# A change to a kernel

A Trainium2 kernel in raw Bass. Each change is traced through the code before it is run; then its result is given, and at the end why.

## The inputs

The reference program's inputs, by name, type and shape:

~~~text
x: float32 [8, 56, 56, 256]
L0_conv_qkv_w: float32 [768, 256]
L0_conv_qkv_b: float32 [768]
L0_conv_lepe_w: float32 [256, 1, 3, 3]
L0_conv_lepe_b: float32 [256]
L0_conv_out_w: float32 [256, 256]
L0_conv_out_b: float32 [256]
L1_conv_wg: float32 [3, 3, 256]
L1_conv_wg1: float32 [3, 3, 256]
L1_conv_g_gamma: float32 [256]
L1_conv_g_beta: float32 [256]
L1_conv_g_mean: float32 [256]
L1_conv_g_var: float32 [256]
L1_conv_g1_gamma: float32 [256]
L1_conv_g1_beta: float32 [256]
L1_conv_g1_mean: float32 [256]
L1_conv_g1_var: float32 [256]
L1_conv_out_gamma: float32 [256]
L1_conv_out_beta: float32 [256]
L1_conv_out_mean: float32 [256]
L1_conv_out_var: float32 [256]
L2_conv_w_qkv: float32 [256, 768]
L2_conv_b_qkv: float32 [768]
L2_conv_w_g1: float32 [256, 64]
L2_conv_b_g1: float32 [64]
L2_conv_w_g2: float32 [64, 2]
L2_conv_b_g2: float32 [2]
L2_conv_dw_kernel: float32 [3, 3, 1, 256]
L2_conv_dw_bias: float32 [256]
L2_conv_w_proj: float32 [256, 256]
L2_conv_b_proj: float32 [256]
L3_conv_w: float32 [3, 3, 256, 256]
~~~

## The kernel

This version passes the check below. Parts that the changes do not touch are left out, as marked.

~~~python
from contextlib import ExitStack
import numpy as np
import concourse.bass as bass
from concourse import mybir
ALU = mybir.AluOpType
ACT = mybir.ActivationFunctionType
AX = mybir.AxisListType
F32 = mybir.dt.float32
BF16 = mybir.dt.bfloat16
F16 = mybir.dt.float16
U32 = mybir.dt.uint32
SP, POOL = mybir.EngineType.SP, mybir.EngineType.Pool
P = 128
H = W = 56
C = 256
N = H * W
PW = W + 2
PN = (H + 2) * PW
TAPS = 9
CHUNK = 448
CHUNKS = N // CHUNK
TOK = 112
R0, S0 = 7, 8
REG0, TOK0 = R0 * R0, S0 * S0
TOPK = 4
HD = 32
TILES = 4
KEYS0 = TOPK * TOK0
KEPT = KEYS0 // 8
VS = 4
LAPS = (REG0 - 1) // (2 * VS)
TAP_PARTS = (range(0, 3), range(3, 5), range(5, 7), range(7, 9))
REMOVED = -1.0e30
SCALE0 = float(C) ** -0.5
R2, S2 = 8, 7
REG2, TOK2 = R2 * R2, S2 * S2
KEYS2 = TOPK * TOK2
HK2 = 2 * TOK2
SCALE2 = float(C // 8) ** -0.5
VW2 = 64
VOFF2 = 16
DT = 0.2
STEPS = 5
BN_EPS = 0.001
ROWS1 = 14
CH1 = H // ROWS1
E1 = ROWS1 * W
class Stage:
    def __init__(self, sem, per, credit=0):
        self.sem, self.per, self.credit = sem, per, credit
    def at(self, img, k):
        return self.sem, img * self.per + (k + self.credit)
def build_blocks(nc, x, w0_qkv, b0_qkv, w0_lepe, b0_lepe, w0_out, b0_out,
                 w1_g, w1_g1, bn1,
                 w2_qkv, b2_qkv, w2_g1, b2_g1, w2_g2, b2_g2, w2_dw, b2_dw, w2_proj, b2_proj,
                 w3, mats, posd, out, LAYERS=4):
    B = x.shape[0]
    with ExitStack() as ctx:
        stages = []
        def sb(name, shape, dt=F32):
            return ctx.enter_context(nc.sbuf_tensor(name, shape, dt))
        def dram(name, shape, dt=F32):
            return nc.dram_tensor(name, shape, dt, kind="Internal").ap()
        def stage(name, per, credit=0):
            stages.append(Stage(ctx.enter_context(nc.semaphore(name)), per, credit))
            return stages[-1]
        q_dram = dram("q_dram", [P, REG0, 2, TOK0])
        k_dram = dram("k_dram", [P, REG0, 2, TOK0])
        v_dram = dram("v_dram", [REG0, TOK0, C])
        q2_dram = dram("q2_dram", [P, REG2, 2, TOK2])
        k2_dram = dram("k2_dram", [P, REG2, 2, TOK2])
        v2_dram = dram("v2_dram", [REG2, TOK2, C])
        idx0_dram = dram("idx0_dram", [REG0, TOPK], U32)
        idx2_dram = dram("idx2_dram", [REG2, TOPK], U32)
        gw_dram = dram("gw_dram", [REG2, TOPK])
        bank = ctx.enter_context(nc.psum_tensor("bank", [P, 8, 512], F32))
        res = sb("res", [P, 2, N])
        xnp = sb("xnp", [P, 2, H + 2, PW])
        vpad = sb("vpad", [P, 2 * PN + 2 * E1])
        att = sb("att", [P, 2, N])
        w0t = sb("w0t", [P, 2, 3, 2, P])
        o0t = sb("o0t", [P, 2, 2, P])
        w2s = sb("w2s", [P, 2, 3 * C])
        p2s = sb("p2s", [P, 2, C])
        diag = sb("diag", [P, TAPS, 2, P])
        mat = sb("mat", [P, 6, P])
        w3s = sb("w3s", [P, TAPS, 2, C], BF16)
        wg1s = sb("wg1s", [P, 2, REG2])
        wg2s = sb("wg2s", [REG2, 4])
        bg2s = sb("bg2s", [1, 2 + REG2])
        posd_s = sb("posd_s", [REG2, 3, REG2])
        diag_g1 = sb("diag_g1", [P, TAPS, 2, P])
        bias0 = sb("bias0", [P, 3, 2])
        bias2 = sb("bias2", [P, 3, 2])
# ... lines 95 to 106 left out
        SC = 13056
        scratch = sb("scratch", [P, SC])
        ident = mat[:, 0, :]
# ... lines 110 to 112 left out
        def carve(n, **shape):
            assert top[0] + n <= SC, (top[0], n)
            v = scratch[:, top[0]:top[0] + n]
            top[0] += n
            return v
# ... lines 118 to 147 left out
        osb = carve(TILES * HD).rearrange("p (j d) -> p j d", j=TILES)
# ... lines 149 to 180 left out
        def v2_view(a, shift):
            o = a * V2A + VOFF2 + shift
            return vpad[:, o:o + REG2 * VW2].rearrange("p (w y x) -> p w y x", y=8, x=8)
        VP0 = vpad[:, 0:2 * PN].rearrange("p (a y x) -> p a y x", a=2, y=H + 2)
        passed = ctx.enter_context(nc.semaphore("passed"))
# ... lines 186 to 221 left out
        NR = (R0, R2)
# ... lines 223 to 225 left out
        v_padded = [stage(f"v_padded{l}", NR[l], 1) for l in range(2)]
        v_turned = [stage(f"v_turned{l}", 4 * NR[l], 1) for l in range(2)]
        vtk_evac = [stage(f"vtk_evac{l}", 4 * NR[l], 4) for l in range(2)]
# ... lines 229 to 239 left out
        NT = REG0 * TILES
        scored = stage("scored", NT)
        s_copied = stage("s_copied", NT, 4)
        topk_step = ctx.enter_context(nc.semaphore("topk_step"))
# ... lines 244 to 249 left out
        o_norm = stage("o_norm", REG0, 1)
        o_turned = stage("o_turned", REG0, 1)
        o_evac = stage("o_evac", REG0, 1)
        lepe_mm = stage("lepe_mm", 2 * R0)
        lepe_evac = stage("lepe_evac", 2 * R0, 1)
# ... lines 255 to 285 left out
        diag_made = [stage(f"diag_made{k}", 1) for k in range(4)]
# ... lines 287 to 295 left out
        BLK = (S0 * S0 * R0, S2 * S2 * R2)
        SS, RR = (S0, S2), (R0, R2)
        def region_view(img3, l, row):
            s = SS[l]
            return img3[:, bass.ds(row * s, s), :].rearrange("p y (w x) -> p w y x", x=s)
        CREDITS = [st for st in stages if st.credit]
        CONSTS = 16 * (7 + 9 + 10)
        block = ctx.enter_context(nc.Block())
        def sp_project(sp, img, l):
            R, T = RR[l], (TOK0, TOK2)[l]
            qd, kd, vd = ((q_dram, k_dram, v_dram), (q2_dram, k2_dram, v2_dram))[l]
            with sp.Fori(0, R) as i:
                sp.wait_ge(*qk_evac_a[l].at(img, 3 * i + 3))
                sp.sem_inc(passed, 1)
                sp.wait_ge(*qkv_evac_v[l].at(img, 3 * i + 1))
                sp.dma_start(qd[:, bass.ds(i * R, R)], qks[l][:, 0]).then_inc(qk_out[l].sem, 16)
                sp.dma_start(kd[:, bass.ds(i * R, R)], qks[l][:, 1]).then_inc(qk_out[l].sem, 16)
                sp.wait_ge(*vtk_evac[l].at(img, 4 * i + 4))
                sp.dma_start(vd[bass.ds(i * R, R)].rearrange("w t c -> t w c"), vtk[0:T, 0:R]).then_inc(v_out[l].sem, 16)
            idd = (idx0_dram, idx2_dram)[l]
            sp.wait_ge(*idx_found[l].at(img, 1))
# ... lines 317 to 322 left out
        def numbers(engine, at, n, limit):
            return nc.values_load_multi_w_load_instructions(idx_row[0:1, bass.ds(at, n)], engines=(engine,), min_val=0, max_val=limit - 1)[1]
        def sp_gather0(sp, img):
            def gather(r, s, v, wait, wait_v):
                ids = numbers(SP, r * TOPK, TOPK, REG0)
                if wait:
                    sp.wait_ge(*scored.at(img, (r - 1) * TILES))
                sp.dma_start(qg[:, s], q_dram[:, bass.ds(r, 1)].rearrange("p r a t -> p (r a) t")).then_inc(kq_in[s].sem, 16)
                for t in range(TOPK):
                    sp.dma_start(kg[:, s, t], k_dram[:, bass.ds(ids[t], 1)].rearrange("p r a t -> p (r a) t")).then_inc(kq_in[s].sem, 16)
                if wait_v:
                    sp.wait_ge(*pv_done.at(img, r - VS + 1))
                for t in range(TOPK):
                    sp.dma_start(vg[64 * (t % 2):64 * (t % 2) + 64, v, t // 2], v_dram[bass.ds(ids[t], 1)].rearrange("r t c -> (r t) c")).then_inc(v_in[v].sem, 16)
            sp.sem_inc(passed, 1)
            for r in range(VS):
# ... lines 339 to 343 left out
        def sp_gather2(sp, img):
# ... lines 345 to 350 left out
            def gather(u, s, wait):
                sp.sem_inc(passed, 1)
                ids = numbers(SP, 2 * u * TOPK, 2 * TOPK, REG2)
                if wait:
                    sp.wait_ge(*scored2.at(img, u - 1))
                sp.dma_start(q2g[:, s, :, :, 0:TOK2].rearrange("p i a t -> p (i a) t"), q2_dram[:, bass.ds(2 * u, 2)].rearrange("p r a t -> p (r a) t")).then_inc(kq2_in[s].sem, 16)
                for i in range(2):
                    for t in range(TOPK):
                        sp.dma_start(k2g[:, s, i, t], k2_dram[:, bass.ds(ids[i * TOPK + t], 1)].rearrange("p r a t -> p (r a) t")).then_inc(kq2_in[s].sem, 16)
            gather(0, 0, False)
            gather(1, 1, False)
# ... lines 362 to 364 left out
        def pool_gather2(pool, img):
            def gather(u, s, wait):
                ids = numbers(POOL, 2 * u * TOPK, 2 * TOPK, REG2)
                if wait:
                    pool.wait_ge(*pv2_done.at(img, u - VS + 1))
                for i in range(2):
                    for t in range(TOPK):
                        pool.dma_start(v2g[TOK2 * (t % 2):TOK2 * (t % 2) + TOK2, s, i, t // 2],
                                     v2_dram[bass.ds(ids[i * TOPK + t], 1)].rearrange("r t c -> (r t) c")).then_inc(v2_in[s].sem, 16)
            pool.wait_ge(*v_out[1].at(img, 16 * R2))
            pool.wait_ge(*idx_in[1].at(img, 16))
# ... lines 376 to 381 left out
        def sp_store(sp, img):
            for g in range(CHUNKS):
                s = g % 2
                sp.wait_ge(*y_evac.at(img, 2 * g + 2))
                sp.dma_start(out[img, 8 * g:8 * g + 8].rearrange("(k y) x c -> (y x) k c", k=4), tok[0:TOK, s]).then_inc(y_out[s].sem, 16)
            sp.wait_ge(*y_out[0].at(img, 64))
            sp.sem_inc(passed, 1)
            sp.wait_ge(*y_out[1].at(img, 48))
            sp.sem_inc(passed, 1)
        def pe_gn(pe, img, n):
            pe.wait_ge(*gn_ms.at(img, n + 1))
            pe.matmul(bank[:, 7, 0:4], lhsT=mat[:, 1, :], rhs=ms[:, :, :].rearrange("p q s -> p (q s)"), start=True, stop=True).then_inc(gn_grp.sem, 1)
            pe.wait_ge(*xn_a.at(img, n + 1))
            pe.wait_ge(*xn_v.at(img, n + 1))
        def weight(l, q, kind, a):
            return w0t[:, q, kind, a, :] if l == 0 else w2s[:, q, kind * C + a * P:kind * C + (a + 1) * P]
        def pe_project(pe, img, l):
            R, T, n = RR[l], (TOK0, TOK2)[l], BLK[l]
            pe.wait_ge(*pooled[l].at(img, 1))
            for kind in range(2):
# ... lines 402 to 410 left out
            if l == 1:
# ... lines 412 to 414 left out
                pe.wait_ge(*hid_relu.at(img, 1))
                pe.sem_inc(passed, 1)
                pe.matmul(bank[0:REG2, 4, 0:2], lhsT=hid[0:REG2, :], rhs=wg2s[:, 0:2], start=True, stop=False)
                pe.matmul(bank[0:REG2, 4, 0:2], lhsT=bg2s[:, 2:2 + REG2], rhs=bg2s[:, 0:2], start=False, stop=True).then_inc(gate_mm.sem, 1)
                pe.wait_ge(*gwt_done.at(img, 1))
                pe.sem_inc(passed, 1)
            pe.wait_ge(*idx_found[l].at(img, 1))
            pe.sem_inc(passed, 1)
            with pe.Fori(0, R) as i:
                for kind in range(3):
                    for a in range(2):
                        m = 2 * kind + a
                        if m < 3:
                            pe.wait_ge(*qk_evac_a[l].at(img, 3 * i + m - 2))
                        else:
                            pe.wait_ge(*qkv_evac_v[l].at(img, 3 * i + m - 5))
                        for q in range(2):
                            mm = pe.matmul(bank[:, m, 0:n], lhsT=weight(l, q, kind, a),
                                           rhs=region_view(xnp[:, q, 1:H + 1, 1:W + 1], l, i), start=q == 0, stop=q == 1)
                        mm.then_inc(qkv_mm[l].sem, 1)
                pe.wait_ge(*qkv_evac_v[l].at(img, 3 * i + 3))
                for u in range(4):
                    pe.wait_ge(*vtk_evac[l].at(img, 4 * i + u - 1))
                    pe.sem_inc(passed, 1)
                    for w in range(2 * u, min(2 * u + 2, R)):
                        for a in range(2):
                            t = pe.transpose(bank[0:T, 6 + u % 2, (w % 2) * C + a * P:(w % 2) * C + (a + 1) * P],
                                             vrow[:, a, w * T:(w + 1) * T], ident)
                    t.then_inc(v_turned[l].sem, 1)
        def pe_attend0(pe, img):
            def score(r, s, j):
                pe.wait_ge(*s_copied.at(img, r * TILES + j - 3))
                for a in range(2):
                    m = pe.matmul(bank[64 * a:64 * a + 64, j, 0:KEYS0], lhsT=qg[32 * j:32 * j + 32, s, a, :],
                                  rhs=kg[32 * j:32 * j + 32, s, :, a, :], start=True, stop=True)
                m.then_inc(scored.sem, 1)
            def turn(r, j):
                pe.wait_ge(*kept.at(img, r * TILES + j + 1))
                pe.wait_ge(*pt_evac.at(img, r * TILES + j))
                for c in range(2):
                    t = pe.transpose(bank[:, 4, c * P:(c + 1) * P], ee[:, j, c * P:(c + 1) * P], ident)
                t.then_inc(p_turned.sem, 1)
            def values(r, s, v, j):
                pe.wait_ge(*pt_evac.at(img, r * TILES + j + 1))
                if j == 0:
                    pe.wait_ge(*o_norm.at(img, r))
                for a in range(2):
                    for c in range(2):
                        m = pe.matmul(bank[64 * a:64 * a + 64, 6, j * HD:(j + 1) * HD],
                                      lhsT=pt[:, j % 2, c, a * 64:a * 64 + 64],
                                      rhs=vg[:, v, c, a * P + 32 * j:a * P + 32 * j + HD], start=c == 0, stop=c == 1)
                if j == TILES - 1:
                    m.then_inc(pv_done.sem, 1)
            def turn_out(r):
                pe.wait_ge(*o_norm.at(img, r + 1))
                pe.wait_ge(*lepe_evac.at(img, 2 * (r // R0) + 2))
                pe.wait_ge(*o_evac.at(img, r))
                pe.sem_inc(passed, 1)
                pe.matmul(bank[:, 5, 0:2 * TOK0], lhsT=ident, rhs=att[:, :, bass.ds(r * TOK0, TOK0)], start=True, stop=False)
                pe.matmul(bank[:, 5, 0:2 * TOK0], lhsT=osb[:, :, :].rearrange("p j d -> p (j d)"), rhs=ident, start=False, stop=True).then_inc(o_turned.sem, 1)
            def lepe(row, a, taps, wait=True):
                if taps[0] == 0:
                    pe.wait_ge(*lepe_evac.at(img, 2 * row + a))
                for t in taps:
                    m = pe.matmul(bank[:, 7, 0:BLK[0]], lhsT=diag[:, t, a, :], rhs=region_view(VP0[:, a, t // 3:t // 3 + H, t % 3:t % 3 + W], 0, row),
                                  start=t == 0, stop=t == TAPS - 1)
                if taps[-1] == TAPS - 1:
                    m.then_inc(lepe_mm.sem, 1)
            def region(r, v, nth_next, nth, first=False, last=False, ahead=None):
                s = v % 2
                if not first:
                    values(r - 1, 1 - s, (v - 1) % VS, TILES - 1)
                if not last:
                    pe.wait_ge(*kq_in[1 - s].at(img, 80 * nth_next))
                    for j in range(TILES):
                        score(r + 1, 1 - s, j)
                for j in range(TILES):
                    if ahead:
                        lepe(*ahead, TAP_PARTS[j])
                    turn(r, j)
                    if j > 0:
                        if j == 1:
                            pe.wait_ge(*v_in[v].at(img, 64 * nth))
                        values(r, s, v, j - 1)
                if not first:
                    turn_out(r - 1)
            def lap(i, last=False):
                for n in range(1, 2 * VS + 1):
                    region(2 * VS * i + n, n % VS, VS * i + (n + 1) // 2 + 1, 2 * i + n // VS + 1, last=last and n == 2 * VS,
                           ahead=(i + 1, n - 1) if n <= 2 else None)
            pe.wait_ge(*kq_in[0].at(img, 80))
            for j in range(TILES):
                score(0, 0, j)
            pe.wait_ge(*diag_made[0].at(img, 1))
            pe.wait_ge(*v_padded[0].at(img, R0))
            lepe(0, 0, range(TAPS))
            region(0, 0, 1, 1, first=True, ahead=(0, 1))
            with pe.Fori(0, LAPS - 1) as i:
                lap(i)
            lap(LAPS - 1, last=True)
            values(REG0 - 1, 0, 0, TILES - 1)
            turn_out(REG0 - 1)
        def pe_output(pe, img, l):
            R, n = RR[l], BLK[l]
            pe.wait_ge(*(o_evac.at(img, REG0) if l == 0 else out2_evac.at(img, NP2)))
            pe.sem_inc(passed, 1)
            with pe.Fori(0, R) as i:
                for q in range(2):
                    pe.wait_ge(*om_evac[l].at(img, 2 * i + q - 1))
                    for a in range(2):
                        lhs = o0t[:, a, q, :] if l == 0 else p2s[:, a, q::2]
                        m = pe.matmul(bank[:, 2 + q, 0:n], lhsT=lhs, rhs=att[:, a, bass.ds(i * n, n)], start=a == 0, stop=a == 1)
                    m.then_inc(om_mm[l].sem, 1)
        def pe_layer1(pe, img):
            def conv(i, which, q):
                d, done = ((diag, g_mm), (diag_g1, g1_mm))[which]
                for h in range(2):
                    for t in range(TAPS):
                        m = pe.matmul(bank[:, 2 * q + h, 0:E1 // 2], lhsT=d[:, t, q, :],
                                      rhs=xnp[:, q, bass.ds(i * ROWS1 + h * (ROWS1 // 2) + t // 3, ROWS1 // 2), t % 3:t % 3 + W],
                                      start=t == 0, stop=t == TAPS - 1)
                m.then_inc(done.sem, 1)
            def piece(i, n):
                if n == 2:
                    pe.wait_ge(*ax_evac.at(img, 2 * i + 2))
                conv(i, n // 2, n % 2)
            def shift(src, first, second):
                for h in range(2):
                    e = slice(h * (E1 // 2), (h + 1) * (E1 // 2))
                    pe.matmul(bank[:, 4 + h, 0:E1 // 2], lhsT=mat[:, first, :], rhs=src[:, 1, e], start=True, stop=True)
                    m = pe.matmul(bank[:, 6 + h, 0:E1 // 2], lhsT=mat[:, second, :], rhs=src[:, 0, e], start=True, stop=True)
                return m
            def chunk(i, ahead):
                pe.wait_ge(*ay_evac.at(img, 2 * i + 2))
                shift(ay1, 4, 5).then_inc(e_diff.sem, 1)
                pe.wait_ge(*h_set.at(img, i + 1))
                for k in range(STEPS):
                    if k > 0:
                        pe.wait_ge(*h_ready.at(img, STEPS * i + k))
                    shift((hA, hB)[k % 2], 2, 3).then_inc(shifted.sem, 1)
                    if ahead and k < 4:
                        piece(i + 1, k)
            pe.wait_ge(*diag_made[2].at(img, 1))
            for n in range(4):
                piece(0, n)
            with pe.Fori(0, CH1 - 1) as i:
                chunk(i, True)
            chunk(CH1 - 1, False)
        def pe_attend2(pe, img):
            def score(u, s, nth):
                pe.wait_ge(*kq2_in[s].at(img, 144 * nth))
                pe.wait_ge(*logit2.at(img, u - 1))
                for i in range(2):
                    for a in range(2):
                        m = pe.matmul(bank[64 * i:64 * i + 64, s, 0:KEYS2], lhsT=q2g[:, s, i, a, :], rhs=k2g[:, s, i, :, a, :], start=a == 0, stop=a == 1)
                m.then_inc(scored2.sem, 1)
            def pair(u, v, ahead, nth_v):
                s = v % 2
                if ahead is not None:
                    score(u + 1, 1 - s, ahead)
                pe.wait_ge(*out2_evac.at(img, u - 1))
                for a in range(2):
                    for t in range(TAPS):
                        pe.matmul(bank[:, 4 + s, 2 * a * TOK2:2 * (a + 1) * TOK2], lhsT=diag[:, t, a, :],
                                  rhs=v2_view(a, (t // 3 - 1) * 8 + t % 3 - 1)[:, bass.ds(2 * u, 2), 0:S2, 0:S2], start=a == 0 and t == 0, stop=False)
                pe.wait_ge(*weighted2.at(img, u + 1))
                pe.wait_ge(*pt2_evac.at(img, u - 1))
                for c in range(2):
                    t = pe.transpose(bank[0:HK2, 2 + s, c * P:(c + 1) * P], w2p[:, s, c * HK2:(c + 1) * HK2], ident)
                t.then_inc(turned2.sem, 1)
                pe.wait_ge(*v2_in[v].at(img, 128 * nth_v))
                pe.wait_ge(*pt2_evac.at(img, u + 1))
                pe.sem_inc(passed, 1)
                for a in range(2):
                    for i in range(2):
                        for c in range(2):
                            m = pe.matmul(bank[:, 4 + s, (2 * a + i) * TOK2:(2 * a + i + 1) * TOK2], lhsT=v2g[0:HK2, v, i, c, a * P:(a + 1) * P],
                                          rhs=pt2[0:HK2, s, c, 64 * i:64 * i + TOK2], start=False, stop=(a, i, c) == (1, 1, 1))
                m.then_inc(pv2_done.sem, 1)
            pe.wait_ge(*diag_made[3].at(img, 1))
            pe.wait_ge(*v_padded[1].at(img, R2))
            pe.sem_inc(passed, 1)
            score(0, 0, 1)
# ... lines 598 to 607 left out
            def chunk(g, b):
                pe.wait_ge(*c3_added.at(img, 2 * g - 2))
                n = 0
                for k in (2, 1, 0):
                    for t in range(TAPS):
                        for q in range(2):
                            for o in range(2):
                                m = pe.matmul(bank[:, b + o, 0:CHUNK], lhsT=w3s[:, t, q, o::2],
                                              rhs=parts[k][:, q, bass.ds(8 * g + t // 3, 8), t % 3:t % 3 + W], start=n == 0, stop=n == 6 * TAPS - 1)
                            n += 1
                m.then_inc(c3_mm.sem, 1)
# ... lines 619 to 622 left out
        def pe_store(pe, img):
            pe.wait_ge(*res_done.at(img, LAYERS))
            for g in range(CHUNKS):
                for k2 in range(2):
                    b = 4 + (2 * g + k2) % 4
                    if g >= 2:
                        pe.wait_ge(*y_evac.at(img, 2 * g + k2 - 3))
                    for k in range(2):
                        for q in range(2):
                            o = g * CHUNK + (2 * k2 + k) * TOK
                            t = pe.transpose(bank[0:TOK, b, k * C + q * P:k * C + (q + 1) * P], res[:, q, o:o + TOK], ident)
                    t.then_inc(y_turned.sem, 1)
        def act_gn(act, img, n):
            act.wait_ge(*gn_var.at(img, n + 1))
            act.activation(gm[:, 2:3], gm[:, 1:2], ACT.Sqrt).then_inc(gn_sqrt.sem, 1)
            act.wait_ge(*gn_coef.at(img, n + 1))
            act.activation(xnp[:, 1, 1:H + 1, 1:W + 1], res[:, 1, :].rearrange("p (y x) -> p y x", x=W), ACT.Identity,
                           bias=gm[:, 4:5], scale=gm[:, 3:4]).then_inc(xn_a.sem, 1)
        def act_project(act, img, l):
# ... lines 642 to 645 left out
            with act.Fori(0, R) as i:
# ... lines 647 to 653 left out
                for u in range(4):
# ... lines 655 to 658 left out
                    act.activation(vtk[0:T, 2 * u:w1], bank[0:T, 6 + u % 2, 0:(w1 - 2 * u) * C].rearrange("p (w c) -> p w c", c=C),
                                   ACT.Copy).then_inc(vtk_evac[l].sem, 1)
        def act_gate(act, img):
            act.wait_ge(*hid_mm.at(img, 1))
            act.activation(hid[0:REG2, :], bank[0:REG2, 5, 0:REG2], ACT.Relu, bias=wg2s[:, 2:3]).then_inc(hid_relu.sem, 1)
            act.wait_ge(*gate_neg.at(img, 1))
            act.activation(sig[0:REG2, 2:4], sig[0:REG2, 2:4], ACT.Exp).then_inc(gate_exp.sem, 1)
            act.wait_ge(*gate_one.at(img, 1))
            act.activation(sig[0:REG2, 2:4], sig[0:REG2, 2:4], ACT.Ln).then_inc(gate_ln.sem, 1)
            act.wait_ge(*dist_done.at(img, 1))
            act.activation(gauss[0:REG2, :], gauss[0:REG2, :], ACT.Exp, scale=-0.5, accum_out=gsum[0:REG2, 0:1]).then_inc(gauss_exp.sem, 1)
        def act_attend2(act, img):
            def exp(u, s):
                act.wait_ge(*logit2.at(img, u + 1))
                act.wait_ge(*weighted2.at(img, u - 1))
                act.activation(e2[:, s], lg2[:, s], ACT.Exp, bias=max2[:, s:s + 1], scale=SCALE2, accum_out=z2[:, s:s + 1]).then_inc(exped2.sem, 1)
            def pair(u, s, last=False):
                if not last:
                    exp(u + 1, 1 - s)
                act.wait_ge(*turned2.at(img, u + 1))
                act.activation(pt2[0:HK2, s], bank[0:HK2, 2 + s, 0:2 * P].rearrange("p (c n) -> p c n", c=2), ACT.Copy).then_inc(pt2_evac.sem, 1)
                act.wait_ge(*pv2_done.at(img, u + 1))
                for a in range(2):
                    m = act.activation(att[:, a, bass.ds(u * HK2, HK2)], bank[:, 4 + s, 2 * a * TOK2:2 * (a + 1) * TOK2], ACT.Identity,
                                       bias=dw2_b[:, a:a + 1])
                m.then_inc(out2_evac.sem, 1)
            act.wait_ge(*v_padded[1].at(img, R2))
            act.wait_ge(*qk_out[1].at(img, 32 * R2))
            act.wait_ge(*v_out[1].at(img, 16 * R2))
            exp(0, 0)
            with act.Fori(0, NP2 // 2 - 1) as n:
                pair(2 * n, 0)
                pair(2 * n + 1, 1)
            pair(NP2 - 2, 0)
            pair(NP2 - 1, 1, last=True)
        def act_layer3(act, img):
            for q in range(2):
                act.activation(parts[0][:, q], xnp[:, q], ACT.Copy).then_inc(part_made[0].sem, 1)
            for q in range(2):
                act.wait_ge(*rest_made.at(img, q + 1))
                act.activation(parts[1][:, q], xnp[:, q], ACT.Copy).then_inc(part_made[1].sem, 1)
        def act_attend0(act, img):
            def copy(r, s, j):
                act.wait_ge(*scored.at(img, r * TILES + j + 1))
                act.activation(sc_sb[:, s, j, :], bank[:, j, 0:KEYS0], ACT.Copy, scale=SCALE0).then_inc(s_copied.sem, 1)
            def exps(r, s, j):
                act.wait_ge(*topped.at(img, r * TILES + j + 1))
                act.wait_ge(*p_turned.at(img, r * TILES + j - 3))
                act.activation(ebest[:, j], best[:, s, j, :], ACT.Exp, bias=nmax[:, s, j:j + 1], accum_out=zsum[:, s, j:j + 1])
                act.activation(er[:, j, :], rem[:, j, :], ACT.Exp, bias=nmax[:, s, j:j + 1])
                act.activation(ee[:, j, :], sc_sb[:, s, j, :], ACT.Exp, bias=nmax[:, s, j:j + 1]).then_inc(exped.sem, 1)
            def evac(r, j):
                act.wait_ge(*p_turned.at(img, r * TILES + j + 1))
                act.activation(pt[:, j % 2], bank[:, 4, 0:2 * P].rearrange("p (c n) -> p c n", c=2), ACT.Copy).then_inc(pt_evac.sem, 1)
            def out_evac(r):
                act.wait_ge(*o_turned.at(img, r + 1))
                act.activation(att[:, :, bass.ds(r * TOK0, TOK0)], bank[:, 5, 0:2 * TOK0].rearrange("p (a t) -> p a t", a=2), ACT.Copy).then_inc(o_evac.sem, 1)
            def evac_lepe(row, a):
                act.wait_ge(*lepe_mm.at(img, 2 * row + a + 1))
                act.activation(att[:, a, bass.ds(row * BLK[0], BLK[0])], bank[:, 7, 0:BLK[0]], ACT.Identity, bias=lepe_b[:, a:a + 1]).then_inc(lepe_evac.sem, 1)
            def region(r, s, first=False, last=False):
                if not first:
                    evac(r - 1, TILES - 1)
                for j in range(TILES):
                    if not last and j % 2 == 0:
                        copy(r + 1, 1 - s, j)
                        copy(r + 1, 1 - s, j + 1)
                    exps(r, s, j)
                    if j > 0:
                        evac(r, j - 1)
                if not first:
                    out_evac(r - 1)
            act.wait_ge(*v_padded[0].at(img, R0))
            act.wait_ge(*qk_out[0].at(img, 32 * R0))
            act.wait_ge(*v_out[0].at(img, 16 * R0))
            for j in range(TILES):
                copy(0, 0, j)
            evac_lepe(0, 0)
            region(0, 0, first=True)
            evac_lepe(0, 1)
            def lap(i, last=False):
                for n in range(1, 2 * VS + 1):
                    region(2 * VS * i + n, n % 2, last=last and n == 2 * VS)
                    if n <= 2:
                        evac_lepe(i + 1, n - 1)
            with act.Fori(0, LAPS - 1) as i:
                lap(i)
            lap(LAPS - 1, last=True)
            evac(REG0 - 1, TILES - 1)
            out_evac(REG0 - 1)
        def act_output(act, img, l):
            R, n = RR[l], BLK[l]
            b = (out0_b, proj_b)[l]
            with act.Fori(0, R) as i:
                for q in range(2):
                    act.wait_ge(*om_mm[l].at(img, 2 * i + q + 1))
                    act.wait_ge(*om_added[l].at(img, 2 * i + q - 1))
                    act.activation(otmp[:, 0, q, 0:n], bank[:, 2 + q, 0:n], ACT.Identity, bias=b[:, q:q + 1]).then_inc(om_evac[l].sem, 1)
        def act_layer1(act, img):
            for q in range(2):
                m = act.activation(VP0[:, q, 1:H + 1, 1:W + 1], res[:, q, :].rearrange("p (y x) -> p y x", x=W), ACT.Identity,
                                   bias=gm[:, 4:5], scale=gm[:, 3:4])
            m.then_inc(mirror_in.sem, 1)
            def evac_conv(i, which):
                mm, out_, done = ((g_mm, ax1, ax_evac), (g1_mm, ay1, ay_evac))[which]
                for q in range(2):
                    act.wait_ge(*mm.at(img, 2 * i + q + 1))
                    act.activation(out_[:, q].rearrange("p (h n) -> p h n", h=2), bank[:, 2 * q:2 * q + 2, 0:E1 // 2], ACT.Relu,
                                   bias=bnc[:, which, q, 1:2], scale=bnc[:, which, q, 0:1]).then_inc(done.sem, 1)
            def chunk(i, ahead):
                act.wait_ge(*y1_added.at(img, i))
                evac_conv(i, 1)
                for n, (src, dst) in enumerate(((hA, cpx), (hB, cpy))):
                    act.wait_ge(*sobel_done.at(img, 2 * i + n + 1))
                    act.activation(dst, src, ACT.Square, scale=0.5).then_inc(squared.sem, 1)
                act.wait_ge(*coef_done.at(img, i + 1))
                rows = xnp[:, :, bass.ds(i * ROWS1 + 1, ROWS1), 1:W + 1]
                act.activation(hA.rearrange("p q (y x) -> p q y x", x=W), rows, ACT.Copy)
                act.activation(hB.rearrange("p q (y x) -> p q y x", x=W), rows, ACT.Copy).then_inc(h_set.sem, 1)
                if ahead:
                    evac_conv(i + 1, 0)
                act.wait_ge(*h_ready.at(img, STEPS * i + STEPS))
# ... lines 781 to 783 left out
            evac_conv(0, 0)
            with act.Fori(0, CH1 - 1) as i:
                chunk(i, True)
            chunk(CH1 - 1, False)
        def act_store(act, img):
            for g in range(CHUNKS):
                for k2 in range(2):
                    act.wait_ge(*y_turned.at(img, 2 * g + k2 + 1))
                    if g >= 2 and k2 == 0:
                        act.wait_ge(*y_out[g % 2].at(img, 16 * (g // 2)))
                    act.activation(tok[0:TOK, g % 2, 2 * k2:2 * k2 + 2].rearrange("p k (c q) -> p k q c", q=2),
                                   bank[0:TOK, 4 + (2 * g + k2) % 4, :].rearrange("p (k q c) -> p k q c", k=2, q=2), ACT.Copy).then_inc(y_evac.sem, 1)
        def dve_gn(dve, img, n, eps):
            for q in range(2):
# ... lines 798 to 828 left out
            dve.sem_inc(passed, 1)
        def dve_diag(dve, k, w, dst=None):
            d = diag if dst is None else dst
            for t in range(TAPS):
                for a in range(2):
                    dve.tensor_scalar(d[:, t, a, :], ident, w[:, a, t:t + 1], None, ALU.mult)
            dve.drain().then_inc(diag_made[k].sem, 1)
        def dve_project(dve, img, l):
            R, T, n, s = RR[l], (TOK0, TOK2)[l], BLK[l], SS[l]
# ... lines 838 to 862 left out
            with dve.Fori(0, R) as i:
                for m in range(3, 6):
# ... lines 865 to 869 left out
                    else:
                        if m == 4:
                            dve.wait_ge(*v_padded[l].at(img, i))
                            dve.wait_ge(*v_turned[l].at(img, 4 * i))
                        dst = vrow[:, a, 0:n].rearrange("p (w t) -> p w t", w=R)
                    dve.tensor_scalar(dst, bank[:, m, 0:n].rearrange("p (w t) -> p w t", w=R), bias[:, kind, a:a + 1], None, ALU.add).then_inc(qkv_evac_v[l].sem, 1)
        def dve_gate(dve, img):
            g = sig[0:REG2]
# ... lines 878 to 913 left out
        def dve_attend2(dve, img):
            def gw(u):
                return gws[:, bass.ds(u, 1), :].rearrange("p u t -> p (u t)").unsqueeze(2).to_broadcast([P, TOPK, TOK2])
            v3 = lambda a: a.rearrange("p (t n) -> p t n", t=TOPK)
            def logits(u, s):
                dve.wait_ge(*scored2.at(img, u + 1))
                dve.wait_ge(*exped2.at(img, u - 1))
                dve.tensor_tensor(v3(lg2[:, s]), v3(bank[:, s, 0:KEYS2]), gw(u), ALU.mult)
                dve.drain()
                dve.reduce_max(max2[:, s:s + 1], lg2[:, s], AX.X)
                dve.drain()
                dve.tensor_scalar(max2[:, s:s + 1], max2[:, s:s + 1], -SCALE2, None, ALU.mult).then_inc(logit2.sem, 1)
            def weights(u, s):
                dve.wait_ge(*exped2.at(img, u + 1))
                dve.reciprocal(rz2[:, s:s + 1], z2[:, s:s + 1])
                dve.drain()
                dve.wait_ge(*turned2.at(img, u - 1))
                dve.scalar_tensor_tensor(v3(w2p[:, s]), v3(e2[:, s]), rz2[:, s:s + 1], gw(u), ALU.mult, ALU.mult).then_inc(weighted2.sem, 1)
            dve.wait_ge(*v_padded[1].at(img, R2))
            dve.wait_ge(*qk_out[1].at(img, 32 * R2))
            dve.wait_ge(*v_out[1].at(img, 16 * R2))
            dve.wait_ge(*gw_in.at(img, 32))
            logits(0, 0)
            with dve.Fori(0, NP2 // 2 - 1) as n:
                logits(2 * n + 1, 1)
                weights(2 * n, 0)
# ... lines 940 to 944 left out
        def dve_layer3(dve, img):
# ... lines 946 to 953 left out
            def chunk(g, b):
                dve.wait_ge(*c3_mm.at(img, g + 1))
                for o in range(2):
                    r = res[:, o, bass.ds(g * CHUNK, CHUNK)]
                    dve.tensor_tensor(r, r, bank[:, b + o, 0:CHUNK], ALU.add).then_inc(c3_added.sem, 1)
            with dve.Fori(0, CHUNKS // 2) as i:
                chunk(2 * i, 0)
                chunk(2 * i + 1, 2)
            chunk(CHUNKS - 1, 0)
            dve.drain().then_inc(res_done.sem, 1)
        def dve_attend0(dve, img):
            def pair(r, s, h):
                j0 = 2 * h
                dve.wait_ge(*s_copied.at(img, r * TILES + j0 + 2))
                dve.wait_ge(*exped.at(img, (r - 1) * TILES + j0 + 2))
                dve.sem_inc(passed, 1)
                n = 0
                for k in range(4):
                    for j in (j0, j0 + 1):
                        src = sc_sb[:, s, j] if k == 0 else rem[:, j]
                        if k > 0:
                            dve.wait_ge(topk_step, n - 1)
                        dve.max(best[:, s, j, 8 * k:8 * k + 8], src).then_inc(topk_step, 1)
                        n += 1
                    for j in (j0, j0 + 1):
                        src = sc_sb[:, s, j] if k == 0 else rem[:, j]
                        dve.wait_ge(topk_step, n - 1)
                        ins = dve.match_replace(rem[:, j], best[:, s, j, 8 * k:8 * k + 8], src, REMOVED)
                        ins.then_inc(topk_step, 1)
                        n += 1
                dve.tensor_scalar(nmax[:, s, j0:j0 + 2], best[:, s, j0:j0 + 2, 0], -1.0, None, ALU.mult).then_inc(topped.sem, 2)
                dve.wait_ge(topk_step, n)
                dve.sem_clear(topk_step)
            def norm(r, s):
                dve.wait_ge(*exped.at(img, (r + 1) * TILES))
                dve.reciprocal(rz[:, s], zsum[:, s])
                dve.drain()
                dve.wait_ge(*pv_done.at(img, r + 1))
                dve.wait_ge(*o_turned.at(img, r))
                dve.tensor_tensor(osb[:, :, :], bank[:, 6, 0:P].rearrange("p (j d) -> p j d", j=TILES),
                                  rz[:, s].unsqueeze(2).to_broadcast([P, TILES, HD]), ALU.mult).then_inc(o_norm.sem, 1)
            def region(r, s, first=False):
                pair(r, s, 0)
                if not first:
                    norm(r - 1, 1 - s)
                pair(r, s, 1)
            dve.wait_ge(*v_padded[0].at(img, R0))
            dve.wait_ge(*qk_out[0].at(img, 32 * R0))
            dve.wait_ge(*v_out[0].at(img, 16 * R0))
            region(0, 0, first=True)
            with dve.Fori(0, 24) as i:
                region(2 * i + 1, 1)
                region(2 * i + 2, 0)
            norm(48, 0)
        def tt(eng, out_, a, b, op):
            eng.tensor_tensor(out_, a, b, op)
            eng.drain()
        def dve_bn(dve):
            dve.tensor_scalar(bns[:, :, 3:12:4], bns[:, :, 3:12:4], BN_EPS, None, ALU.add)
            dve.drain().then_inc(bn_var.sem, 1)
            dve.wait_ge(bn_sqrt.sem, 1)
            dve.reciprocal(bns[:, :, 3:12:4], bns[:, :, 3:12:4])
            dve.drain()
            for n in range(3):
                k = 4 * n
                tt(dve, bnc[:, n, :, 0:1], bns[:, :, k:k + 1], bns[:, :, k + 3:k + 4], ALU.mult)
                tt(dve, bnc[:, n, :, 1:2], bns[:, :, k + 2:k + 3], bnc[:, n, :, 0:1], ALU.mult)
                tt(dve, bnc[:, n, :, 1:2], bns[:, :, k + 1:k + 2], bnc[:, n, :, 1:2], ALU.subtract)
                if n < 2:
                    dve.tensor_scalar(bnc[:, n], bnc[:, n], DT, None, ALU.mult)
                    dve.drain()
            dve.drain().then_inc(bn_ready.sem, 1)
        def dve_layer1(dve, img):
            def rolled(op, out_, coef, h, by):
                o, c, v = (a.rearrange("p q (y x) -> p (q y) x", x=W) for a in (out_, coef, h))
                if by > 0:
                    dve.tensor_tensor(o[:, :, 1:W], c[:, :, 1:W], v[:, :, 0:W - 1], op)
                    dve.tensor_tensor(o[:, :, 0:1], c[:, :, 0:1], v[:, :, W - 1:W], op)
                else:
                    dve.tensor_tensor(o[:, :, 0:W - 1], c[:, :, 0:W - 1], v[:, :, 1:W], op)
                    dve.tensor_tensor(o[:, :, W - 1:W], c[:, :, W - 1:W], v[:, :, 0:1], op)
                dve.drain()
            def banks(b):
                return bank[:, b:b + 2, 0:E1 // 2]
            def halves(a):
                return a.rearrange("p (h n) -> p h n", h=2)
            def sobel(i, out_, tmp, across):
                def d(k):
                    if across:
                        return [VP0[:, :, bass.ds(i * ROWS1 + k, ROWS1), x:x + W] for x in (2, 0)]
                    return [VP0[:, :, bass.ds(i * ROWS1 + y, ROWS1), k:k + W] for y in (2, 0)]
                v4 = lambda a: a.rearrange("p q (y x) -> p q y x", x=W)
                tt(dve, v4(out_), *d(1), ALU.subtract)
# ... lines 1047 to 1052 left out
            def stt(out_, a, scalar, b, op0, op1):
                dve.scalar_tensor_tensor(out_, a, scalar, b, op0, op1)
                dve.drain()
            def coefficients(i):
                sobel(i, hA, acc, True)
                sobel(i, hB, prod, False)
                dve.wait_ge(*squared.at(img, 2 * i + 2))
                tt(dve, cmx, cpx, cpy, ALU.mult)
# ... lines 1061 to 1119 left out
        def pool_project(pool, img, l):
            R, n = RR[l], BLK[l]
            with pool.Fori(0, R) as i:
                pool.wait_ge(*qkv_evac_v[l].at(img, 3 * i + 3))
                for a in range(2):
# ... lines 1125 to 1130 left out
                    pool.tensor_copy(dst, src)
                pool.drain().then_inc(v_padded[l].sem, 1)
        def pool_attend0(pool, img):
            with pool.Fori(0, REG0) as r:
                for j in range(TILES):
                    pool.wait_ge(*exped.at(img, r * TILES + j + 1))
                    pool.tensor_tensor(ee[:, j, :], ee[:, j, :], er[:, j, :], ALU.subtract).then_inc(kept.sem, 1)
# ... lines 1138 to 1159 left out
        def pool_output(pool, img, l):
            R, n, s = RR[l], BLK[l], SS[l]
            with pool.Fori(0, R) as i:
                for q in range(2):
                    pool.wait_ge(*om_evac[l].at(img, 2 * i + q + 1))
                    v = region_view(res[:, q, :].rearrange("p (y x) -> p y x", x=W), l, i)
                    pool.tensor_tensor(v, v, otmp[:, 0, q, 0:n].rearrange("p (w y x) -> p w y x", w=R, y=s), ALU.add).then_inc(om_added[l].sem, 1)
            pool.drain().then_inc(res_done.sem, 1)
        @block.sync
        def _(sp):
            def const(dst, src):
                sp.dma_start(dst, src).then_inc(const_in.sem, 16)
# ... lines 1172 to 1195 left out
            sp.dma_start(small[:, 6:8], b2_proj.rearrange("(p q) -> p q", q=2)).then_inc(const_in.sem, 16)
            sp.dma_start(w3raw.rearrange("p (t q f) -> p t q f", t=TAPS, q=2), w3.rearrange("y x (p q) f -> p (y x) q f", q=2)).then_inc(const_in.sem, 16)
            with nc.allow_non_contiguous_dma("parameters of single channels"):
                for a in range(2):
# ... lines 1200 to 1263 left out
        def _(act):
# ... lines 1265 to 1269 left out
            with act.Fori(0, B) as img:
                for g in range(CHUNKS):
                    act.wait_ge(*x_turned.at(img, 2 * g + 1))
                    act.activation(res[:, 0, g * CHUNK:(g + 1) * CHUNK], bank[:, (2 * g) % 8, 0:CHUNK], ACT.Copy).then_inc(x_evac_a.sem, 1)
                act_gn(act, img, 0)
                act_project(act, img, 0)
# ... lines 1276 to 1362 left out
_INS = ["x", "L0_conv_qkv_w", "L0_conv_qkv_b", "L0_conv_lepe_w", "L0_conv_lepe_b", "L0_conv_out_w", "L0_conv_out_b",
# ... lines 1364 to 1380 left out
def kernel(LAYERS=4, **inputs):
# ... lines 1382 to 1387 left out
    ap = {n: nc.dram_tensor(f"in_{n}", a.shape, mybir.dt.from_np(a.dtype), kind="ExternalInput").ap() for n, a in arrays.items()}
    out = nc.dram_tensor("out_x", arrays["x"].shape, F32, kind="ExternalOutput").ap()
# ... lines 1390 to 1394 left out
~~~

## The check

Each version is built for the chip and then run in the instruction-level simulator with its race detector on. The run must end, and the outputs must be finite and agree with the reference within bounds. A version can fail by a data race, a semaphore race, a deadlock, NaN or inf, wrong values, a read of memory that it has not written, or a refusal by the build. The simulator fills memory that was never written with NaN and refuses most reads of bytes that still belong to an earlier tile.

## Change 1, to the kernel above

~~~diff
--- before.py
+++ after.py
@@ -29,7 +29,8 @@
 KEPT = KEYS0 // 8
 VS = 4
 LAPS = (REG0 - 1) // (2 * VS)
-TAP_PARTS = (range(0, 3), range(3, 5), range(5, 7), range(7, 9))
+SECOND_HALF = {1: range(0, 3), 2: range(3, 6), 3: range(6, 9)}
+FIRST_HALF = {4: range(0, 2), 5: range(2, 4), 6: range(4, 6), 7: range(6, 8), 8: range(8, 9)}
 REMOVED = -1.0e30
 SCALE0 = float(C) ** -0.5
 R2, S2 = 8, 7
@@ -451,16 +452,16 @@
             def turn(r, j):
                 pe.wait_ge(*kept.at(img, r * TILES + j + 1))
                 pe.wait_ge(*pt_evac.at(img, r * TILES + j))
+                if j == 0:
+                    pe.wait_ge(*o_evac.at(img, r - 1))
                 for c in range(2):
                     t = pe.transpose(bank[:, 4, c * P:(c + 1) * P], ee[:, j, c * P:(c + 1) * P], ident)
                 t.then_inc(p_turned.sem, 1)
             def values(r, s, v, j):
                 pe.wait_ge(*pt_evac.at(img, r * TILES + j + 1))
-                if j == 0:
-                    pe.wait_ge(*o_norm.at(img, r))
                 for a in range(2):
                     for c in range(2):
-                        m = pe.matmul(bank[64 * a:64 * a + 64, 6, j * HD:(j + 1) * HD],
+                        m = pe.matmul(bank[64 * a:64 * a + 64, 5 + s, j * HD:(j + 1) * HD],
                                       lhsT=pt[:, j % 2, c, a * 64:a * 64 + 64],
                                       rhs=vg[:, v, c, a * P + 32 * j:a * P + 32 * j + HD], start=c == 0, stop=c == 1)
                 if j == TILES - 1:
@@ -468,10 +469,9 @@
             def turn_out(r):
                 pe.wait_ge(*o_norm.at(img, r + 1))
                 pe.wait_ge(*lepe_evac.at(img, 2 * (r // R0) + 2))
-                pe.wait_ge(*o_evac.at(img, r))
                 pe.sem_inc(passed, 1)
-                pe.matmul(bank[:, 5, 0:2 * TOK0], lhsT=ident, rhs=att[:, :, bass.ds(r * TOK0, TOK0)], start=True, stop=False)
-                pe.matmul(bank[:, 5, 0:2 * TOK0], lhsT=osb[:, :, :].rearrange("p j d -> p (j d)"), rhs=ident, start=False, stop=True).then_inc(o_turned.sem, 1)
+                pe.matmul(bank[:, 4, 2 * P:3 * P], lhsT=ident, rhs=att[:, :, bass.ds(r * TOK0, TOK0)], start=True, stop=False)
+                pe.matmul(bank[:, 4, 2 * P:3 * P], lhsT=osb[:, :, :].rearrange("p j d -> p (j d)"), rhs=ident, start=False, stop=True).then_inc(o_turned.sem, 1)
             def lepe(row, a, taps, wait=True):
                 if taps[0] == 0:
                     pe.wait_ge(*lepe_evac.at(img, 2 * row + a))
@@ -480,39 +480,49 @@
                                   start=t == 0, stop=t == TAPS - 1)
                 if taps[-1] == TAPS - 1:
                     m.then_inc(lepe_mm.sem, 1)
-            def region(r, v, nth_next, nth, first=False, last=False, ahead=None):
+            def region(r, v, nth_next, nth, first=False, second=False, last=False, ahead=None):
                 s = v % 2
                 if not first:
                     values(r - 1, 1 - s, (v - 1) % VS, TILES - 1)
+                if not first and not second:
+                    turn_out(r - 2)
                 if not last:
                     pe.wait_ge(*kq_in[1 - s].at(img, 80 * nth_next))
                     for j in range(TILES):
                         score(r + 1, 1 - s, j)
                 for j in range(TILES):
-                    if ahead:
-                        lepe(*ahead, TAP_PARTS[j])
                     turn(r, j)
                     if j > 0:
                         if j == 1:
                             pe.wait_ge(*v_in[v].at(img, 64 * nth))
                         values(r, s, v, j - 1)
-                if not first:
-                    turn_out(r - 1)
-            def lap(i, last=False):
+                    if j == 1 and ahead:
+                        lepe(*ahead)
+            def lap(i, first=False, last=False):
                 for n in range(1, 2 * VS + 1):
-                    region(2 * VS * i + n, n % VS, VS * i + (n + 1) // 2 + 1, 2 * i + n // VS + 1, last=last and n == 2 * VS,
-                           ahead=(i + 1, n - 1) if n <= 2 else None)
+                    if n in SECOND_HALF:
+                        ahead = (i + 1, 1, SECOND_HALF[n])
+                    else:
+                        ahead = None if last else (i + 2, 0, FIRST_HALF[n])
+                    region(2 * VS * i + n, n % VS, VS * i + (n + 1) // 2 + 1, 2 * i + n // VS + 1, second=first and n == 1,
+                           last=last and n == 2 * VS, ahead=ahead)
+            pe.wait_ge(*diag_made[0].at(img, 1))
+            pe.wait_ge(*v_padded[0].at(img, R0))
+            pe.wait_ge(*vtk_evac[0].at(img, 4 * R0))
+            pe.sem_inc(passed, 1)
+            lepe(0, 0, range(TAPS))
             pe.wait_ge(*kq_in[0].at(img, 80))
             for j in range(TILES):
                 score(0, 0, j)
-            pe.wait_ge(*diag_made[0].at(img, 1))
-            pe.wait_ge(*v_padded[0].at(img, R0))
-            lepe(0, 0, range(TAPS))
-            region(0, 0, 1, 1, first=True, ahead=(0, 1))
-            with pe.Fori(0, LAPS - 1) as i:
+            lepe(0, 1, range(TAPS))
+            region(0, 0, 1, 1, first=True, ahead=(1, 0, range(TAPS)))
+            lap(0, first=True)
+            with pe.Fori(1, LAPS - 1) as i:
                 lap(i)
             lap(LAPS - 1, last=True)
             values(REG0 - 1, 0, 0, TILES - 1)
+            turn_out(REG0 - 2)
+            pe.wait_ge(*o_evac.at(img, REG0 - 1))
             turn_out(REG0 - 1)
         def pe_output(pe, img, l):
             R, n = RR[l], BLK[l]
@@ -712,13 +722,15 @@
                 act.activation(pt[:, j % 2], bank[:, 4, 0:2 * P].rearrange("p (c n) -> p c n", c=2), ACT.Copy).then_inc(pt_evac.sem, 1)
             def out_evac(r):
                 act.wait_ge(*o_turned.at(img, r + 1))
-                act.activation(att[:, :, bass.ds(r * TOK0, TOK0)], bank[:, 5, 0:2 * TOK0].rearrange("p (a t) -> p a t", a=2), ACT.Copy).then_inc(o_evac.sem, 1)
+                act.activation(att[:, :, bass.ds(r * TOK0, TOK0)], bank[:, 4, 2 * P:3 * P].rearrange("p (a t) -> p a t", a=2), ACT.Copy).then_inc(o_evac.sem, 1)
             def evac_lepe(row, a):
                 act.wait_ge(*lepe_mm.at(img, 2 * row + a + 1))
                 act.activation(att[:, a, bass.ds(row * BLK[0], BLK[0])], bank[:, 7, 0:BLK[0]], ACT.Identity, bias=lepe_b[:, a:a + 1]).then_inc(lepe_evac.sem, 1)
-            def region(r, s, first=False, last=False):
+            def region(r, s, first=False, second=False, last=False):
                 if not first:
                     evac(r - 1, TILES - 1)
+                if not first and not second:
+                    out_evac(r - 2)
                 for j in range(TILES):
                     if not last and j % 2 == 0:
                         copy(r + 1, 1 - s, j)
@@ -726,25 +738,28 @@
                     exps(r, s, j)
                     if j > 0:
                         evac(r, j - 1)
-                if not first:
-                    out_evac(r - 1)
             act.wait_ge(*v_padded[0].at(img, R0))
             act.wait_ge(*qk_out[0].at(img, 32 * R0))
             act.wait_ge(*v_out[0].at(img, 16 * R0))
+            evac_lepe(0, 0)
             for j in range(TILES):
                 copy(0, 0, j)
-            evac_lepe(0, 0)
+            evac_lepe(0, 1)
             region(0, 0, first=True)
-            evac_lepe(0, 1)
-            def lap(i, last=False):
+            evac_lepe(1, 0)
+            def lap(i, first=False, last=False):
                 for n in range(1, 2 * VS + 1):
-                    region(2 * VS * i + n, n % 2, last=last and n == 2 * VS)
-                    if n <= 2:
-                        evac_lepe(i + 1, n - 1)
-            with act.Fori(0, LAPS - 1) as i:
+                    region(2 * VS * i + n, n % 2, second=first and n == 1, last=last and n == 2 * VS)
+                    if n == max(SECOND_HALF):
+                        evac_lepe(i + 1, 1)
+                    if n == max(FIRST_HALF) and not last:
+                        evac_lepe(i + 2, 0)
+            lap(0, first=True)
+            with act.Fori(1, LAPS - 1) as i:
                 lap(i)
             lap(LAPS - 1, last=True)
             evac(REG0 - 1, TILES - 1)
+            out_evac(REG0 - 2)
             out_evac(REG0 - 1)
         def act_output(act, img, l):
             R, n = RR[l], BLK[l]
@@ -990,13 +1005,13 @@
                 dve.drain()
                 dve.wait_ge(*pv_done.at(img, r + 1))
                 dve.wait_ge(*o_turned.at(img, r))
-                dve.tensor_tensor(osb[:, :, :], bank[:, 6, 0:P].rearrange("p (j d) -> p j d", j=TILES),
+                dve.tensor_tensor(osb[:, :, :], bank[:, 5 + s, 0:P].rearrange("p (j d) -> p j d", j=TILES),
                                   rz[:, s].unsqueeze(2).to_broadcast([P, TILES, HD]), ALU.mult).then_inc(o_norm.sem, 1)
             def region(r, s, first=False):
                 pair(r, s, 0)
+                pair(r, s, 1)
                 if not first:
                     norm(r - 1, 1 - s)
-                pair(r, s, 1)
             dve.wait_ge(*v_padded[0].at(img, R0))
             dve.wait_ge(*qk_out[0].at(img, 32 * R0))
             dve.wait_ge(*v_out[0].at(img, 16 * R0))
~~~

### Trace

1. The diff, in order.
   - `TAP_PARTS` gives way to `SECOND_HALF` and `FIRST_HALF`.
   - `turn` gains a wait on `o_evac` at j == 0.
   - `values` loses its `o_norm` wait and writes bank `5 + s` instead of 6.
   - `turn_out` loses its `o_evac` wait and writes bank 4, columns 256..383, instead of bank 5.
   - PE `region` calls `turn_out(r - 2)` near its start and `lepe` after j == 1. `lap` picks tap ranges, lap 0 is peeled, and `Fori` starts at 1.
   - The PE prologue gains a `vtk_evac` wait and reorders `lepe`. The epilogue gets two `turn_out` calls.
   - ACT: `out_evac` reads bank 4 and is one region later. The order of `evac_lepe` changes.
   - DVE: `norm` reads bank `5 + s` and follows both `pair` calls.

2. Parity of banks 5 and 6. PE uses s = v % 2 with v = n % 4 and r = 8i + n, so s = r % 2. `values(r - 1, 1 - s, ...)` matches. DVE runs `region(2i+1, 1)` and `region(2i+2, 0)`, with `norm(r - 1, 1 - s)` and finally `norm(48, 0)`. The last PE call is `values(48, 0, 0, 3)`. Region 0 is in bank 5, region 1 in bank 6 and region 48 in bank 5 on both sides.

3. Can `values(r, s, v, 0)` overwrite a bank that `norm(r - 2)` still reads, now that the `o_norm` wait is gone? Region r runs `turn_out(r - 2)` first, whose `o_norm.at(img, r - 1)` has value r with the credit, so r - 1 norms are done (0..r-2). For r = 2 it is value 2, `norm(0)` done, and then bank 5 is rewritten. For r = 25, `norm(23)` is done before bank 6 is rewritten. For r = 48, `norm(46)` is done. Regions 0 and 1 have no earlier norm. Closed by `pe.wait_ge(*o_norm.at(img, r + 1))` in `turn_out`.

4. Earlier users of banks 5 and 6. Projection puts m = 5 in bank 5. DVE reads it, Pool waits for `qkv_evac_v` at 3i + 3, and PE waits for `v_padded` at R0. Banks 6 and 7 hold the value transposes read by ACT. The new wait is `vtk_evac[0].at(img, 28)`: value 28 + 4 = 32 on image 0, and the semaphore ends at 4 credits plus 28 increments = 32. It is reachable and covers every read of banks 6 and 7, so the earlier `lepe(0, 0)` into bank 7 is safe. Scores into banks 0..3 still follow `kq_in`, which follows the stores and thus the evacuations.

5. Bank 4 is shared by probability transposes (columns 0..255) and `turn_out` (256..383); does PE ever write it while ACT reads?
   - `turn_out(r - 2)` follows `values(r - 1, ..., 3)`, which waited `pt_evac` at 4r: every ACT read of columns 0..255 through region r - 1 has ended.
   - `turn(r, 0)` waits `o_evac.at(img, r - 1)`, value r, so r - 1 evacuations (0..r-2) are done. At r = 2, value 2 means `out_evac(0)`; at r = 1, value 1 is the credit alone; at r = 0, the value is 0. No PE write into bank 4 lies between `turn_out(r - 2)` and that wait, because scores use banks 0..3.
   - `turn(r, j)` for j > 0 waits on `pt_evac` as before.
   - The removed `o_evac` wait protected `turn_out(r - 2)` from `out_evac(r - 3)`. `turn(r - 1, 0)` waited for exactly that one.

6. Accumulation in bank 4. The Trainium skill's PSUM page says that a starting matmul clears the written-bits of the whole bank over the quadrants it writes, not the data. `turn_out` starts when the transposed data has been evacuated. Its second matmul, start=False, follows immediately into the same 128 columns, so it adds. Bank 7 is a different bank, so a `lepe` sum left open over several regions keeps its bits. Each `values` group in bank 5 + s opens and closes before the next one starts, and finished columns keep their data.

7. Tap ranges. Halves: 0..2, 3..5, 6..8 for n = 1..3; 0..1, 2..3, 4..5, 6..7, 8 for n = 4..8. Each covers 0..8 once. PE order: (0,0), (0,1), (1,0), then lap i gives (i+1,1), (i+2,0). LAPS = 6; lap 4 gives (5,1), (6,0), lap 5 gives only (6,1). That is 14 = 2 * R0. ACT evacuates (0,0), (0,1), (1,0), then (i+1,1) after n = 3 and (i+2,0) after n = 8 except in the last lap: the same order and count.

8. Can the row be late for `turn_out`? Row k is first needed at `turn_out(7k)`, in PE region 7k + 2. `lepe(k, 1)` ends in region 8(k-1) + 3. For k = 6: region 43 against 44. ACT issues `evac_lepe(6, 1)` after its region 43, before `evac(43, 3)`, on which PE region 44 already waits in `values(43, ...)`. So `turn_out(42)` can proceed. For k = 1: region 3 against 9. A `lepe` start also needs the previous evacuation: (1,1) starts in PE region 1, and `evac_lepe(1, 0)` follows ACT region 0, whose needs PE has already issued. No cycle.

9. Cycle of `norm`, `turn_out` and `out_evac`. PE region r needs `norm(r - 2)`, at the end of DVE region r - 1. That needs `pair(r - 1)`, whose copies ACT made in region r - 2, then `values(r - 2, 3)` at the start of PE region r - 1, and `turn_out(r - 3)` in the same PE region. ACT region r then runs `out_evac(r - 2)` after `evac(r - 1, 3)`, which is what PE needs first. Then `turn(r, 0)` needs exps(r, 0), after `pair(r, 0)`, which DVE issues after `norm(r - 2)`. All edges go backward in time.

10. The tail. PE: `values(48, 3)`, `turn_out(47)`, wait `o_evac.at(48)` = value 49, meaning 0..47 evacuated, then `turn_out(48)`. ACT: `evac(48, 3)`, `out_evac(47)`, `out_evac(48)`. DVE: `norm(47)`, then `norm(48)` waiting `o_turned.at(48)`, met by `turn_out(47)`. `pe_output` waits for `o_evac` at 49 regions. Matched.

11. Two-slot SBUF data under the later `norm`. `norm(r - 1)` reads `zsum[:, 1 - s]` after `pair(r, 1)`; exps(r + 1) rewrite that slot only after `topped` from `pair(r + 1)`, issued after the reciprocal and its `drain`. `osb` is rewritten after `o_turned`. `pt[:, j % 2]` keeps its order, as `turn` and `values` keep theirs. Two `pair` calls back to back clear `topk_step` only after waiting for the full count; regions 0 and the old boundary between regions had that adjacency.

12. Rewrites of `diag` and `vpad` for the next layer are partly out of sight. On DVE the rewrite of `diag` follows `norm(48)`, whose `pv_done` wait is later than the last `lepe` in region 43. `Fori(1, LAPS - 1)` covers laps 1..4 between the peeled 0 and 5. Operands stay fp32, 128 columns, inside a bank.

13. Weighing: no fault is found. The riskiest new access is `turn_out` sharing bank 4 with the transposes that ACT reads. It is closed by the `pt_evac` wait in `values` and by `pe.wait_ge(*o_evac.at(img, r - 1))` in `turn`. The residual risk lies in omitted lines. The forecast is a pass.

Verdict before the run: it passes the check (chance of passing: 88 in 100).

### Result

The version passed the check.

## Why change 1 passed

A near version failed with a data race:

~~~text
PsumBankConflict: PSUM bank conflict (core 0): PE WRITE(bank) and the earlier Activation READ(bank) both use PSUM bank 7, partitions 0-31, and nothing orders them: the earlier instruction is Activation instruction #60 and engine PE is only synchronized with Activation instructions through #58.
Prior Instruction I-6990 : ACT Activation wait:S[v_turned0]>=R[Activation_tmp_6987] out=[dt.float32@scratch_set+4224:[[13056, 64], [1, 256]]] in=[dt.float32@bank_set+3584:[[4096, 64], [1, 256]], 0, 1, 0] func=ActivationFunctionType.Copy  update:S[vtk_evac0]++1
[cut]
~~~

From that version to this one:

~~~diff
--- before.py
+++ after.py
@@ -509,4 +509,5 @@
             pe.wait_ge(*diag_made[0].at(img, 1))
             pe.wait_ge(*v_padded[0].at(img, R0))
+            pe.wait_ge(*vtk_evac[0].at(img, 4 * R0))
             pe.sem_inc(passed, 1)
             lepe(0, 0, range(TAPS))
~~~

The easiest place to break was the first `lepe(0, 0, range(TAPS))`, now moved ahead of the `kq_in` wait. It writes bank 7, which the projection also uses: `bank[0:T, 6 + u % 2, ...]` puts u = 1 and u = 3 there, and ACT copies them out.

PE's own last wait in `pe_project`, `vtk_evac[l].at(img, 4 * i + u - 1)` with i = 6 and u = 3, covers 26 of the 28 copies. `v_padded` rests on DVE's `qkv_evac_v`, not on these copies.

The line that holds is `pe.wait_ge(*vtk_evac[0].at(img, 4 * R0))`: value 28 + 4 = 32 in image 0, so all 28 are done.

The near version lacks only that line. Its message names the ACT read at bank offset 3584 = 7 × 512, 64 partitions by 256 columns, updating `vtk_evac0`: the single window w = 6 at u = 3. It is ACT #60, and PE is synchronized only through #58, two copies short, as 26 of 28 says.

The earlier kernel was protected by order: `lepe` stood after `kq_in`, whose gathers SP issues after its own `vtk_evac` wait in `sp_project`. The rule, that two engines' accesses to one bank and quadrant must be ordered, comes from the message and the Trainium skill's PSUM page.

On a chip. No chip run of this version is shown, and a pass in the simulator leaves that open.

The trace in hindsight. The forecast was right. Step 4 decided it: it names the new `vtk_evac` wait, recounts 28 + 4 = 32, and says it covers the reads of banks 6 and 7. The near run confirms that this wait is needed. Step 13 ranks bank 4 as the riskiest access, while the near run shows bank 7 failing without its wait; steps 3, 5 and 6 close banks 4 to 6 from printed waits. Step 12 rests partly on left-out lines for the rewrites of `diag` and `vpad`; the pass settles that doubt for the checker only.

To carry over. When a PE write into a reused PSUM bank moves ahead of a wait, check whether that wait also covered, through another engine's order, the last reads of the bank. Count how many evacuations PE's remaining waits really cover.
